# A change to a kernel

A Trainium2 kernel in raw Bass. Each change is traced through the code before it is run; then its result is given, and at the end why.

## The inputs

The reference program's inputs, by name, type and shape:

~~~text
x: float32 [8, 128, 128, 128]
L0_conv_Wq: float32 [128, 128]
L0_conv_bq: float32 [128]
L0_conv_Wk: float32 [128, 128]
L0_conv_bk: float32 [128]
L0_conv_Wv: float32 [128, 128]
L0_conv_bv: float32 [128]
L0_conv_W1: float32 [256, 128]
L0_conv_b1: float32 [256]
L0_conv_W2: float32 [128, 256]
L0_conv_b2: float32 [128]
L1_conv_w_conv1_pw: float32 [128, 128, 1, 1]
L1_conv_b_conv1_pw: float32 [128]
L1_conv_w_conv1_dw: float32 [128, 1, 3, 3]
L1_conv_b_conv1_dw: float32 [128]
L1_conv_w_conv2_g: float32 [16, 8, 3, 3]
L1_conv_b_conv2_g: float32 [16]
L1_conv_w_conv2_pw: float32 [16, 8, 1, 1]
L1_conv_b_conv2_pw: float32 [16]
L1_conv_w_conv211: float32 [16, 128, 1, 1]
L1_conv_b_conv211: float32 [16]
L1_conv_attgamma: float32 [1, 16, 1, 1]
L1_conv_ga1: float32 [1, 128, 1, 1]
L1_conv_selfb: float32 [1, 16, 128]
L1_conv_selfw: float32 [1, 16, 2304]
~~~

## The kernel

This version passes the check below. Parts that the changes do not touch are left out, as marked.

~~~python
from contextlib import ExitStack
import concourse.bass as bass
from concourse import mybir
FP32 = mybir.dt.float32
FP32R = mybir.dt.float32r
ALU = mybir.AluOpType
ACT = mybir.ActivationFunctionType
AXIS_X = mybir.AxisListType.X
C = 128
H = W = 128
GS = 8
WIN = GS * GS
HID = 256
BANK = 512
TILES_PER_IMAGE = H // GS
PAIRS = W // GS // 2
HALF = W // 2
ROWS = 16
BANDS_PER_IMAGE = H // ROWS
PAD = 2
WP = W + 2
XROWS = ROWS + 4
EROWS = ROWS + 2
CHUNK_ROWS = BANK // W
CHUNKS = ROWS // CHUNK_ROWS
PW_CHUNKS = XROWS // CHUNK_ROWS
TAPS = 9
NSET = 16
Q = CHUNKS * TAPS
PRODUCTS = 12
TAP_BUFFERS = 4
HALVES = ((0, 10), (10, 18))
VECTOR_MERGES = tuple(TAPS * j + t for j in range(CHUNKS) for t in (0, 2)) + (4, 22)
POOL_MERGES = tuple(TAPS * j + 6 for j in range(CHUNKS))
OPS = [op for q in range(Q) for op in [("product", q)] + [("merge", q - 2)] * (q - 2 in VECTOR_MERGES)]
OP_COUNT = {op: i + 1 for i, op in enumerate(OPS)}
PARTNERS = {q + 1 for q in VECTOR_MERGES + POOL_MERGES}
TERMS = [q for q in range(Q) if q not in PARTNERS]
VECTOR_TERMS = [q for q in TERMS if q not in POOL_MERGES]
TERM_SLOT = {q: q + (7 if q in POOL_MERGES else 3 if q in VECTOR_MERGES else 1) for q in TERMS}
FIRST_TERM = [min((TERM_SLOT[q], q) for q in TERMS if q // TAPS == j)[1] for j in range(CHUNKS)]
LAST_TERM = [max((TERM_SLOT[q], q) for q in TERMS if q // TAPS == j)[1] for j in range(CHUNKS)]
TERM_COUNT = {q: i + 1 for i, q in enumerate(sorted(VECTOR_TERMS, key=lambda q: (TERM_SLOT[q], q)))}
BACK_SLOTS = [TERM_SLOT[LAST_TERM[j]] + 2 for j in range(CHUNKS)]
ATT_HIGH, ATT_LOW = 23.2, 25
CONV_SLOTS = 18
COEFFICIENT_SLOT = 21
PW_SLOTS = [25, 27, 29, 31, 33]
def at_least(engine, semaphore, value):
    if isinstance(value, int) and value <= 0:
        return
    engine.wait_ge(semaphore, value)
def pipelined(engine, steps, parts, step):
    def peeled(s):
        step([s - k if 0 <= s - k < steps else None for k in range(parts)], s % 2)
    for s in range(4):
        peeled(s)
    with engine.Fori(2, steps // 2) as i:
        for s in range(2):
            step([i * 2 + (s - k) for k in range(parts)], s)
    for s in range(steps, steps + parts - 1):
        peeled(s)
def window_pair(image_rows, pair):
    return image_rows[:, :, 2 * GS * pair:2 * GS * (pair + 1)].rearrange("c h (w v) -> c w h v", w=2)
def score_window(slot, half):
    group, odd = divmod(slot, 2)
    return 4 * group + ((3, 1) if odd else (0, 2))[half]
def windows(in_window_order):
    return in_window_order.rearrange("c w (h v) -> c w h v", v=GS)
def mix_tokens(nc, x, x2, Wq, bq, Wk, bk, Wv, bv, W1, b1, W2, b2):
# ... lines 71 to 73 left out
    with ExitStack() as ctx:
        def sb(name, shape, dt=FP32):
            return ctx.enter_context(nc.sbuf_tensor(name, shape, dt))
        def bank(name, banks=1):
            return ctx.enter_context(nc.psum_tensor(name, [C, banks * BANK], FP32))
        def sem(name):
            return ctx.enter_context(nc.semaphore(name))
        raw = sb("raw", [C, 7, C])
        wT = sb("wT", [C, 7, C])
        ident = sb("ident", [C, C])
        bias_q, bias_k, bias_v, bias_2 = (sb(f"bias_{n}", [C, 1]) for n in "qkv2")
        bias_1 = sb("bias_1", [C, 2])
# ... lines 86 to 100 left out
        xo = [sb(f"xo{p}", [C, GS, W]) for p in range(2)]
        ring = [bank(f"ring{p}") for p in range(2)]
        ps_s = bank("ps_s")
        ps_ta = bank("ps_ta", 2)
        ps_w2 = bank("ps_w2", 2)
        loaded = sem("loaded")
        ident_zero, ident_ready = sem("ident_zero"), sem("ident_ready")
# ... lines 108 to 110 left out
        x_in = [sem(f"x_in{p}") for p in range(2)]
# ... lines 112 to 117 left out
        def input_count(m, p):
            return (m - p) // 2 * 16 + 16 if isinstance(m, int) else (m - p) * 8 + 16
        def half(t, h):
            return t[:, :, HALF * h:HALF * (h + 1)]
        def x_tile(n):
            first = (n % TILES_PER_IMAGE) * GS
            return x[bass.ds(n // TILES_PER_IMAGE, 1), :, bass.ds(first, GS), :].rearrange("b c h w -> (b c) h w")
        def x2_tile(n):
            first = (n % TILES_PER_IMAGE) * GS + PAD
            return x2[bass.ds(n // TILES_PER_IMAGE, 1), :, bass.ds(first, GS), :].rearrange("b c h w -> (b c) h w")
        with nc.Block() as block:
            @block.sync
            def _(sp):
# ... lines 131 to 134 left out
                for m in range(2):
                    sp.dma_start(bias_1[:, m:m + 1], b1[m * C:(m + 1) * C].rearrange("(c a) -> c a", a=1)).then_inc(loaded, 16)
                sp.dma_start(xt[0][:, :, :], x_tile(0)).then_inc(x_in[0], 16)
                sp.dma_start(xt[1][:, :, :], x_tile(1)).then_inc(x_in[1], 16)
                sp.wait_ge(zeros_ready, 1)
                for r in (0, H + PAD):
                    sp.dma_start(x2[:, :, r:r + PAD, :].rearrange("b c h w -> c b (h w)"), zero_rows[:, :, :]).then_inc(zeros_stored, 16)
                def load_and_store(n, p, uses, more=True):
                    if more:
                        sp.wait_ge(x1_ready, 2 * n + 2)
                        sp.dma_start(xt[p][:, :, :], x_tile(n + 2)).then_inc(x_in[p], 16)
                    sp.wait_ge(xo_ready, 2 * n + 2)
                    sp.dma_start(x2_tile(n), xo[p][:, :, :]).then_inc(stored[p], 16)
# ... lines 148 to 156 left out
            def _(pool):
                nc.gpsimd.memset(ident[:, :], 0.0).then_inc(ident_zero, 1)
                pool.wait_ge(ident_zero, 1)
                nc.gpsimd.affine_select(out=ident[:, :], in_=ident[:, :], compare_op=ALU.not_equal, fill=1.0, base=0,
                                        pattern=[[-1, C]], channel_multiplier=1).then_inc(ident_ready, 1)
                nc.gpsimd.memset(zero_rows[:, :, :], 0.0).then_inc(zeros_ready, 1)
                nc.gpsimd.memset(probsT[:, :, :], 0.0).then_inc(zeros_ready, 1)
            @block.tensor
            def _(pe):
                pe.wait_ge(loaded, 16 * 13)
                pe.wait_ge(ident_ready, 1)
                for i in range(7):
                    if i >= 2:
                        pe.wait_ge(wt_ready, i - 1)
                    nc.tensor.matmul(ring[i % 2][:, 0:C], raw[:, i, :], ident[:, :], is_transpose=True,
                                     start=True, stop=True).then_inc(wt_done, 1)
                pe.wait_ge(wt_ready, 7)
                def project(m, p, which):
                    if which == 0:
                        at_least(pe, x_in[p], input_count(m, p))
                    for h in range(2):
                        if which == 0 and isinstance(m, int) and m == 1:
                            pe.wait_ge(qkv_ready, 5 + h)
                        elif which == 0:
                            at_least(pe, gelu_ready, 4 * m - 5 + h)
                        else:
                            pe.wait_ge(qkv_ready, 6 * m + 1 + h)
                        nc.tensor.matmul(ring[h][:, :], wT[:, which, :], half(xt[p], h), start=True, stop=True).then_inc(qkv_done, 1)
                def values(m, p):
                    pe.wait_ge(xw_ready, m + 1)
                    for h in range(2):
                        pe.wait_ge(qkv_ready, 6 * m + 3 + h)
                        for j in range(PAIRS // 2):
                            mm = nc.tensor.matmul(ring[h][:, C * j:C * (j + 1)], xw[:, PAIRS * h + 2 * j:PAIRS * h + 2 * j + 2, :], wT[:, 2, :],
                                                  start=(j == 0), stop=(j == PAIRS // 2 - 1), skip_group_check=True)
                        mm.then_inc(qkv_done, 1)
                def window_scores(m):
                    pe.wait_ge(qkv_ready, 6 * m + 4)
                    at_least(pe, centred, m)
                    for a in range(2):
                        for j in range(PAIRS):
                            w = score_window(j, a)
                            mm = nc.tensor.matmul(ps_s[WIN * a:WIN * (a + 1), WIN * j:WIN * (j + 1)],
                                                  q_sb[:, w, :], k_sb[:, w, :],
                                                  start=(j == 0), stop=(j == PAIRS - 1), skip_group_check=True)
                    mm.then_inc(s_done, 1)
                def transpose_probs(n):
                    pe.wait_ge(probs_ready, n + 1)
                    at_least(pe, x1_ready, 2 * n - 1)
                    for g in range(PAIRS // 2):
                        mm = nc.tensor.matmul(ps_ta[:, C * g:C * (g + 1)], probs[:, 2 * g:2 * g + 2, :], ident[:, :],
                                              is_transpose=True, start=True, stop=True)
                    mm.then_inc(t_done, 1)
                def attend(n, p):
                    pe.wait_ge(probsT_ready, n + 1)
                    pe.wait_ge(qkv_ready, 6 * n + 6)
                    for h in range(2):
                        out = ps_ta[:, BANK * h:BANK * (h + 1)].rearrange("c (h w) -> c h w", h=GS)
                        for j in range(PAIRS // 2):
                            pair = h * PAIRS // 2 + j
                            mm = nc.tensor.matmul(window_pair(out, j), vT[p][:, pair, :], probsT[:, pair, :],
                                                  start=(j == 0), stop=(j == PAIRS // 2 - 1), skip_group_check=True)
                        mm.then_inc(av_done, 1)
                def mlp_up(n, front):
                    pe.wait_ge(x1_ready, 2 * n + 2)
                    for h in range(2):
                        for m in range(2):
# ... lines 224 to 229 left out
                            nc.tensor.matmul(ring[m][:, :], wT[:, 3 + m, :], x1[:, 4 * h:4 * h + 4, :],
                                             start=True, stop=True).then_inc(w1_done, 1)
                def mlp_down(n):
                    for h in range(2):
                        pe.wait_ge(gelu_ready, 4 * n + 2 + 2 * h)
                        at_least(pe, xo_ready, 2 * n - 1 + h)
                        for m in range(2):
                            mm = nc.tensor.matmul(ps_w2[:, BANK * h:BANK * (h + 1)], wT[:, 5 + m, :], hidden[:, h, m, :],
                                                  start=(m == 0), stop=(m == 1))
                        mm.then_inc(w2_done, 1)
                def step(items, p):
                    m, n = items
                    if m is not None:
                        project(m, p, 0)
                        project(m, p, 1)
                    if n is not None:
                        transpose_probs(n)
                    if m is not None:
                        values(m, p)
                    if n is not None:
                        attend(n, 1 - p)
                    if m is not None:
                        window_scores(m)
                    if n is not None:
                        mlp_up(n, m is not None)
                        mlp_down(n)
                pipelined(pe, tiles, 2, step)
            @block.scalar
            def _(act):
                act.wait_ge(loaded, 16 * 13)
                act.wait_ge(zeros_ready, 2)
                def step(items, p):
                    m, n = items
                    if m is not None:
                        at_least(act, s_done, m)
                        for i, (dst, bias) in enumerate(((q_sb, bias_q), (k_sb, bias_k))):
                            for h in range(2):
                                act.wait_ge(qkv_done, 6 * m + 2 * i + h + 1)
                                nc.scalar.activation(windows(dst[:, PAIRS * h:PAIRS * (h + 1), :]),
                                                     ring[h][:, :].rearrange("c (h w v) -> c w h v", h=GS, v=GS),
                                                     ACT.Identity, bias=bias[:, 0:1]).then_inc(qkv_ready, 1)
                    if n is not None:
                        act.wait_ge(t_done, n + 1)
                        at_least(act, av_done, 2 * n)
                        low = ps_ta[WIN:C, 0:BANK].rearrange("l (g b k) -> l g b k", b=2, k=WIN)
                        nc.scalar.activation(probsT[0:WIN, :, 0:WIN], ps_ta[0:WIN, 0:BANK].rearrange("l (j k) -> l j k", k=WIN), ACT.Copy)
                        for b in range(2):
                            a = nc.scalar.activation(probsT[WIN:C, b:PAIRS:2, WIN:C], low[:, :, 1 - b, :], ACT.Copy)
                        a.then_inc(probsT_ready, 1)
                    if m is not None:
                        for h in range(2):
                            act.wait_ge(qkv_done, 6 * m + 5 + h)
                            nc.scalar.activation(vT[p][:, 4 * h:4 * h + 4, :], ring[h][:, :].rearrange("c (h w) -> c h w", h=4),
                                                 ACT.Copy).then_inc(qkv_ready, 1)
                    if n is not None:
                        at_least(act, w2_done, 2 * n)
                        for h in range(2):
                            for i in range(2):
                                act.wait_ge(w1_done, 4 * n + 2 * h + i + 1)
                                nc.scalar.activation(hidden[:, h, i, :], ring[i][:, :], ACT.Gelu,
                                                     bias=bias_1[:, i:i + 1]).then_inc(gelu_ready, 1)
                    if m is not None:
                        act.wait_ge(centred, m + 1)
                        at_least(act, probs_ready, m)
                        nc.scalar.activation(expd[:, :, :], scores[:, :, :], ACT.Exp, scale=scale).then_inc(exp_done, 1)
                pipelined(act, tiles, 2, step)
            @block.vector
            def _(dve):
# ... lines 298 to 300 left out
                def stores_done(n, p):
                    if isinstance(n, int):
                        at_least(dve, stored[p], (n - p) // 2 * 16)
                    else:
                        dve.wait_ge(stored[p], (n - p) * 8)
                def step(items, p):
                    m, n = items
                    if m is not None:
                        dve.wait_ge(x_in[p], input_count(m, p))
                        at_least(dve, qkv_done, 6 * m)
                        nc.vector.tensor_copy(windows(xw[:, :, :]), xt[p][:, :, :].rearrange("c h (w v) -> c w h v", v=GS)).then_inc(xw_ready, 1)
                    if n is not None:
                        at_least(dve, w1_done, 4 * n)
                        at_least(dve, xo_ready, 2 * n)
                        for h in range(2):
                            dve.wait_ge(av_done, 2 * n + h + 1)
                            nc.vector.scalar_tensor_tensor(
                                out=half(x1, h), in0=ps_ta[:, BANK * h:BANK * (h + 1)].rearrange("c (h w) -> c h w", h=GS),
                                scalar=bias_v[:, 0:1], in1=half(xt[1 - p], h), op0=ALU.add, op1=ALU.add).then_inc(x1_ready, 1)
                    if m is not None:
                        s = ps_s[:, :].rearrange("k (j l) -> k j l", l=WIN)
                        dve.wait_ge(s_done, m + 1)
                        nc.vector.reduce_max(row_max[:, :], s, AXIS_X).then_inc(maxed, 1)
                        dve.wait_ge(maxed, m + 1)
                        at_least(dve, exp_done, m)
                        nc.vector.tensor_tensor(scores[:, :, :], s, row_max[:, :].unsqueeze(2).to_broadcast([C, PAIRS, WIN]),
                                                ALU.subtract).then_inc(centred, 1)
                    if n is not None:
                        stores_done(n, 1 - p)
                        for h in range(2):
                            dve.wait_ge(w2_done, 2 * n + h + 1)
                            nc.vector.scalar_tensor_tensor(
                                out=xo[1 - p][:, 4 * h:4 * h + 4, :], in0=ps_w2[:, BANK * h:BANK * (h + 1)].rearrange("c (h w) -> c h w", w=W),
                                scalar=bias_2[:, 0:1], in1=x1[:, 4 * h:4 * h + 4, :], op0=ALU.add, op1=ALU.add).then_inc(xo_ready, 1)
                    if m is not None:
                        dve.wait_ge(exp_done, m + 1)
                        nc.vector.reduce_sum(row_sum[:, :], expd[:, :, :], AXIS_X).then_inc(summed, 1)
                        dve.wait_ge(summed, m + 1)
                        nc.vector.reciprocal(row_inv[:, :], row_sum[:, :]).then_inc(inverted, 1)
                        dve.wait_ge(inverted, m + 1)
                        at_least(dve, t_done, m)
                        nc.vector.tensor_tensor(probs[:, :, :], expd[:, :, :], row_inv[:, :].unsqueeze(2).to_broadcast([C, PAIRS, WIN]),
                                                ALU.mult).then_inc(probs_ready, 1)
                pipelined(dve, tiles, 2, step)
def convolve(nc, x2, out, w_pw, b_pw, w_dw, b_dw, w_g, b_g, w_att, b_att, w_211, b_211, gamma, ga1, selfb, selfw):
    images = out.shape[0]
    bands = images * BANDS_PER_IMAGE
    SLOTS = 2 * TAPS + 1
    with ExitStack() as ctx:
        ctx.enter_context(nc.allow_non_contiguous_dma(reason="small transposed weights"))
        def sb(name, shape, dt=FP32):
            return ctx.enter_context(nc.sbuf_tensor(name, shape, dt))
        def bank(name, banks=1):
            return ctx.enter_context(nc.psum_tensor(name, [C, banks * BANK], FP32))
        def sem(name):
            return ctx.enter_context(nc.semaphore(name))
        ident = sb("ident2", [C, C])
        pw_raw = sb("pw_raw", [C, C])
        pwT = sb("pwT", [C, C])
        bias_pw, bias_dw = sb("bias_pw", [C, 1]), sb("bias_dw", [C, 1])
        dw = sb("dw", [C, TAPS])
# ... lines 362 to 371 left out
        ga_row = sb("ga_row", [C, C])
        basis = sb("basis", [C, SLOTS, C], FP32R)
        flag_top, flag_bottom = sb("flag_top", [C, bands]), sb("flag_bottom", [C, bands])
        bias_top, bias_bottom = sb("bias_top", [C, bands]), sb("bias_bottom", [C, bands])
        xin = [sb(f"xin{p}", [C, XROWS, WP]) for p in range(2)]
        e0 = [sb(f"e0_{p}", [C, XROWS, WP]) for p in range(2)]
        enh = [sb(f"enh{p}", [C, 2, EROWS, WP]) for p in range(2)]
        enh_x = sb("enh_x", [C, ROWS, W])
        tap_sb = [sb(f"tap{i}", [C, HALVES[0][1], W]) for i in range(TAP_BUFFERS)]
        h_sb = sb("h_sb", [C, BANK])
        h_up = sb("h_up", [C, BANK])
        h_prod = sb("h_prod", [C, BANK])
        att_hi = sb("att_hi", [C, BANK], FP32R)
        att_lo = sb("att_lo", [C, BANK], FP32R)
        att = [sb(f"att{p}", [C, CHUNKS, BANK], FP32R) for p in range(2)]
        products = sb("products", [C, PRODUCTS, 2, BANK])
        summedT = [sb(f"summedT{i}", [C, BANK]) for i in range(2)]
        out_sb = sb("out_sb", [C, ROWS, W])
        ps_k = [bank(f"ps_k{i}", 2) for i in range(2)]
        ps_t = [bank(f"ps_t{i}") for i in range(2)]
        ps_f = bank("ps_f")
        ps_m = bank("ps_m")
        loaded, zeroed, ident_ready = sem("loaded2"), sem("zeroed"), sem("ident_ready2")
        mask_step, setup_step, pwT_done, basis_ready = sem("mask_step"), sem("setup_step"), sem("pwT_done"), sem("basis_ready")
        flags_ready = sem("flags_ready")
        x_in = [sem(f"band_in{p}") for p in range(2)]
        pw_done, e0_ready = sem("pw_done"), sem("e0_ready")
        conv_done, h_ready, moved, h_prod_ready = sem("conv_done"), sem("h_ready"), sem("moved"), sem("h_prod_ready")
        att_done, att_hi_ready, att_lo_ready = sem("att_done"), sem("att_hi_ready"), sem("att_lo_ready")
        att_in = [sem(f"att_in{p}") for p in range(2)]
        tap_ready, dw_done, enh_ready, enh_x_ready = sem("tap_ready"), sem("dw_done"), sem("enh_ready"), sem("enh_x_ready")
        swapped = [[sem(f"swapped{p}_{h}") for h in range(2)] for p in range(2)]
        k_done, product_ready, term_done = sem("k_done"), sem("product_ready"), sem("term_done")
        pool_merged, pool_term_done = sem("pool_merged"), sem("pool_term_done")
        sum_done, sumT_ready, back_done, out_ready = sem("sum_done"), sem("sumT_ready"), sem("back_done"), sem("out_ready")
        stored = [sem(f"chunk_stored{j}") for j in range(CHUNKS)]
        LOADS = 7 + CHUNKS * 5 + CHUNKS + 4 * 2
        ring_memory = products[:, :, :, :].rearrange("c a s n -> c (a s n)")
        sw_raw = ring_memory[:, 0:2 * TAPS * C]
        basis_full = ring_memory[:, 2 * TAPS * C:2 * TAPS * C + SLOTS * C].rearrange("c (s n) -> c s n", n=C)
        def rounds(n, p, each):
            return (n - p) // 2 * each if isinstance(n, int) else (n - p) * (each // 2)
        def x_band(n):
            return x2[bass.ds(n // BANDS_PER_IMAGE, 1), :, bass.ds((n % BANDS_PER_IMAGE) * ROWS, XROWS), :].rearrange("b c h w -> (b c) h w")
        def out_chunk(n, j):
            first = (n % BANDS_PER_IMAGE) * ROWS + CHUNK_ROWS * j
            return out[bass.ds(n // BANDS_PER_IMAGE, 1), :, bass.ds(first, CHUNK_ROWS), :].rearrange("b c h w -> (b c) h w")
        with nc.Block() as block:
            @block.sync
            def _(sp):
                sp.wait_ge(zeroed, 1)
                count = [0]
                def load(dst, src):
                    sp.dma_start(dst, src).then_inc(loaded, 16)
                    count[0] += 1
                def column(v):
                    return v.rearrange("(c a) -> c a", a=1)
# ... lines 429 to 448 left out
                def swap_channels(m, p, h):
                    sp.wait_ge(enh_ready, 2 * m + h + 1)
                    lo, hi = HALVES[h]
                    for i in range(2):
                        sp.dma_start(enh[p][i:C:2, 1, lo:hi, :], enh[p][1 - i:C:2, 0, lo:hi, :]).then_inc(swapped[p][h], 16)
                def loads(m, p):
                    at_least(sp, enh_x_ready, m - 1)
                    sp.dma_start(xin[p][:, :, 1:W + 1], x_band(m)).then_inc(x_in[p], 16)
                def attention_rows(m, p):
                    sp.wait_ge(att_hi_ready, m + 1)
                    for block_row, src in ((0, att_hi), (1, att_hi), (2, att_lo), (3, att_lo)):
                        if block_row == 2:
                            sp.wait_ge(att_lo_ready, m + 1)
                        for j in range(CHUNKS):
                            sp.dma_start(att[p][32 * block_row:32 * block_row + NSET, j, :].bitcast(FP32),
                                         src[32 * j:32 * j + NSET, :].bitcast(FP32)).then_inc(att_in[p], 16)
                def store(n, j):
                    sp.wait_ge(out_ready, CHUNKS * n + j + 1)
                    sp.dma_start(out_chunk(n, j), out_sb[:, CHUNK_ROWS * j:CHUNK_ROWS * (j + 1), :]).then_inc(stored[j], 16)
                def step(items, p):
                    l, m, n, o = items
                    b = 1 - p
                    if n is not None:
                        swap_channels(n, p, 1)
                    if o is not None:
                        store(o, CHUNKS - 1)
                    if l is not None:
                        loads(l, p)
                    if n is not None:
                        store(n, 0)
                    if m is not None:
                        swap_channels(m, b, 0)
                        attention_rows(m, b)
                    if n is not None:
                        store(n, 1)
                        store(n, 2)
# ... lines 485 to 488 left out
            def _(pool):
# ... lines 490 to 500 left out
                nc.gpsimd.memset(g_mask[:, :], 1.0)
                nc.gpsimd.memset(ident[:, :], 0.0).then_inc(zeroed, 1)
                pool.wait_ge(zeroed, 1)
                nc.gpsimd.affine_select(out=ident[:, :], in_=ident[:, :], compare_op=ALU.not_equal, fill=1.0, base=0,
                                        pattern=[[-1, C]], channel_multiplier=1).then_inc(ident_ready, 1)
                nc.gpsimd.affine_select(out=g_mask[:, :], in_=g_mask[:, :], compare_op=ALU.is_ge, fill=0.0, base=0,
# ... lines 507 to 515 left out
                def add_tap(m, p, h, t):
                    lo, hi = HALVES[h]
                    add = (TAPS - 1) * h + t - 1
                    pool.wait_ge(tap_ready, 2 * TAPS * m + TAPS * h + t + 1)
                    at_least(pool, dw_done, 2 * (TAPS - 1) * m + add)
                    own = enh[p][:, 0, lo:hi, 1:W + 1]
                    nc.gpsimd.tensor_tensor(own, own, tap_sb[add % TAP_BUFFERS][:, 0:hi - lo, :], ALU.add).then_inc(dw_done, 1)
                def add_input(n, p):
                    pool.wait_ge(dw_done, 2 * (TAPS - 1) * (n + 1))
                    at_least(pool, sum_done, CHUNKS * n)
                    nc.gpsimd.tensor_tensor(enh_x[:, :, :], enh[p][:, 0, 1:ROWS + 1, 1:W + 1],
                                            xin[p][:, 2:ROWS + 2, 1:W + 1], ALU.add).then_inc(enh_x_ready, 1)
                def merge(n, index):
                    q = POOL_MERGES[index]
                    pool.wait_ge(product_ready, len(OPS) * n + OP_COUNT["product", q + 1])
                    lead = products[:, q % PRODUCTS, :, :]
                    nc.gpsimd.tensor_tensor(lead, lead, products[:, (q + 1) % PRODUCTS, :, :], ALU.add).then_inc(pool_merged, 1)
                def step(items, p):
                    l, m, n, o = items
                    b = 1 - p
                    def taps(h, first, last):
                        if m is not None:
                            for t in range(first, last):
                                add_tap(m, b, h, t)
                    if o is not None:
                        merge(o, 3)
                    taps(0, 1, 3)
                    if n is not None:
                        add_input(n, p)
                        merge(n, 0)
                    taps(0, 3, 7)
                    if n is not None:
                        merge(n, 1)
                    taps(0, 7, TAPS)
                    taps(1, 1, 4)
                    if n is not None:
                        merge(n, 2)
                    taps(1, 4, TAPS)
                pipelined(pool, bands, 4, step)
            @block.tensor
            def _(pe):
                pe.wait_ge(loaded, 16 * (LOADS))
                pe.wait_ge(ident_ready, 1)
                nc.tensor.matmul(ps_m[:, 0:C], pw_raw[:, :], ident[:, :], is_transpose=True, start=True, stop=True).then_inc(pwT_done, 1)
                pe.wait_ge(basis_ready, 1)
                def pointwise(m, p, c):
                    if c == 0:
                        pe.wait_ge(x_in[p], rounds(m, p, 16) + 16)
                        at_least(pe, att_lo_ready, m)
                    else:
                        pe.wait_ge(e0_ready, PW_CHUNKS * m + c)
                    nc.tensor.matmul(ps_m[:, :], pwT[:, :], xin[p][:, CHUNK_ROWS * c:CHUNK_ROWS * (c + 1), 1:W + 1],
                                     start=True, stop=True).then_inc(pw_done, 1)
                def group_taps(m, p, first, last):
                    for i in range(first, last):
                        t, j = divmod(i, CHUNKS)
                        if i == 0:
                            pe.wait_ge(e0_ready, PW_CHUNKS * m + PW_CHUNKS)
                        dy, dx = divmod(t, 3)
                        r = 1 + CHUNK_ROWS * j + dy
                        mm = nc.tensor.matmul(ps_m[32 * j:32 * j + 32, :], gT[:, t, :], xin[p][:, r:r + CHUNK_ROWS, dx:dx + W],
                                              start=(t == 0), stop=(t == TAPS - 1))
                        if i == TAPS * CHUNKS - 1:
                            mm.then_inc(conv_done, 1)
                def coefficients(m):
                    pe.wait_ge(h_prod_ready, m + 1)
                    nc.tensor.matmul(ps_m[:, :], attA[:, :, :], h_prod[:, :], start=True, stop=False)
                    nc.tensor.matmul(ps_m[:, :], attB[:, :, :], h_sb[:, :], start=False, stop=True).then_inc(att_done, 1)
                def basis_kernels(n, p, q):
                    j, t = divmod(q, TAPS)
                    if q >= 2:
                        pe.wait_ge(product_ready, len(OPS) * n + OP_COUNT["product", q - 2])
                    else:
                        at_least(pe, product_ready, len(OPS) * (n - 1) + OP_COUNT["product", q + Q - 2])
                    for s in range(2):
                        mm = nc.tensor.matmul(ps_k[q % 2][:, BANK * s:BANK * (s + 1)], basis[:, 2 * t + s, :], att[p][:, j, :],
                                              start=True, stop=True)
                    mm.then_inc(k_done, 1)
                def add_term(n, q):
                    j = q // TAPS
                    if q in POOL_MERGES:
                        pe.wait_ge(pool_merged, len(POOL_MERGES) * n + POOL_MERGES.index(q) + 1)
                    else:
                        kind = "merge" if q in VECTOR_MERGES else "product"
                        pe.wait_ge(product_ready, len(OPS) * n + OP_COUNT[kind, q])
                    if q == FIRST_TERM[j]:
                        at_least(pe, sumT_ready, CHUNKS * n + j - 1)
                    for s in range(2):
                        for r in range(CHUNK_ROWS):
                            mm = nc.tensor.matmul(ps_t[j % 2][:, C * r:C * (r + 1)], products[:, q % PRODUCTS, s, C * r:C * (r + 1)],
                                                  ident[:, :], is_transpose=True, start=(q == FIRST_TERM[j] and s == 0 and r == 0),
                                                  stop=False, skip_group_check=True)
                    mm.then_inc(pool_term_done if q in POOL_MERGES else term_done, 1)
                    if q == LAST_TERM[j]:
                        if j == 0:
                            pe.wait_ge(enh_x_ready, n + 1)
                        for r in range(CHUNK_ROWS):
                            mm = nc.tensor.matmul(ps_t[j % 2][:, C * r:C * (r + 1)], enh_x[:, CHUNK_ROWS * j + r, :], ident[:, :],
                                                  is_transpose=True, start=False, stop=(r == CHUNK_ROWS - 1), skip_group_check=True)
                        mm.then_inc(sum_done, 1)
                def back(n, p, j):
                    at_least(pe, out_ready, CHUNKS * n + j)
                    nc.tensor.matmul(ps_f[:, :], basis[:, SLOTS - 1, :], att[p][:, j, :], start=True, stop=False, skip_group_check=True)
                    pe.wait_ge(sumT_ready, CHUNKS * n + j + 1)
                    for r in range(CHUNK_ROWS):
                        mm = nc.tensor.matmul(ps_f[:, C * r:C * (r + 1)], summedT[j % 2][:, C * r:C * (r + 1)], ident[:, :],
                                              is_transpose=True, start=False, stop=(r == CHUNK_ROWS - 1), skip_group_check=True)
                    mm.then_inc(back_done, 1)
                def step(items, p):
                    l, m, n, o = items
                    b = 1 - p
                    for q in range(Q):
                        if n is not None and q + 2 < Q:
                            basis_kernels(n, p, q + 2)
                        elif m is not None and q + 2 >= Q:
                            if q + 2 == Q:
                                pe.wait_ge(att_in[b], rounds(m, b, 256) + 256)
                            basis_kernels(m, b, q + 2 - Q)
                        for band, parity, slot in ((o, b, q + Q), (n, p, q)):
                            if band is not None:
                                for at in sorted(TERMS, key=lambda at: (TERM_SLOT[at], at)):
                                    if TERM_SLOT[at] == slot:
                                        add_term(band, at)
                                if slot in BACK_SLOTS:
                                    back(band, parity, BACK_SLOTS.index(slot))
                        if m is not None:
                            if q < CONV_SLOTS:
                                group_taps(m, b, 2 * q, 2 * q + 2)
                            if q == COEFFICIENT_SLOT:
                                coefficients(m)
                        if l is not None and q in PW_SLOTS:
                            pointwise(l, p, PW_SLOTS.index(q))
                pipelined(pe, bands, 4, step)
            @block.scalar
            def _(act):
                act.wait_ge(flags_ready, 1)
                def e0_rows(m, p, c):
                    act.wait_ge(pw_done, PW_CHUNKS * m + c + 1)
                    if c == 0:
                        at_least(act, tap_ready, 2 * TAPS * (m - 1))
                    ps = ps_m[:, :].rearrange("c (h w) -> c h w", w=W)
                    pieces = [(0, 4, bias_pw[:, 0:1])]
                    if c == 0:
                        pieces = [(0, 2, bias_top[:, bass.ds(m, 1)]), (2, 4, bias_pw[:, 0:1])]
                    if c == PW_CHUNKS - 1:
                        pieces = [(0, 2, bias_pw[:, 0:1]), (2, 4, bias_bottom[:, bass.ds(m, 1)])]
                    for lo, hi, bias in pieces:
                        a = nc.scalar.activation(e0[p][:, CHUNK_ROWS * c + lo:CHUNK_ROWS * c + hi, 1:W + 1], ps[:, lo:hi, :],
                                                 ACT.Identity, bias=bias)
                    a.then_inc(e0_ready, 1)
                def h_rows(m):
                    act.wait_ge(conv_done, m + 1)
                    nc.scalar.activation(h_sb[:, :], ps_m[:, :], ACT.Identity, bias=bias_h[:, 0:1]).then_inc(h_ready, 1)
                def att_high(m, p):
                    act.wait_ge(att_done, m + 1)
                    if isinstance(m, int) and m == 0:
                        pass
                    else:
                        act.wait_ge(att_in[1 - p], rounds(m - 1, 1 - p, 256) + 256)
                    nc.scalar.activation(att_hi[:, :], ps_m[:, :], ACT.Identity, bias=bias_att[:, 0:1]).then_inc(att_hi_ready, 1)
                def clear_outside(m, p, h):
                    act.wait_ge(dw_done, (TAPS - 1) * (2 * m + h + 1))
                    row, flag = ((0, flag_top), (EROWS - 1, flag_bottom))[h]
                    nc.scalar.activation(enh[p][:, 0, row, 1:W + 1], enh[p][:, 0, row, 1:W + 1], ACT.Copy,
                                         scale=flag[:, bass.ds(m, 1)]).then_inc(enh_ready, 1)
                def sum_out(n, j):
                    act.wait_ge(sum_done, CHUNKS * n + j + 1)
                    at_least(act, back_done, CHUNKS * n + j - 1)
                    nc.scalar.activation(summedT[j % 2][:, :], ps_t[j % 2][:, :], ACT.Copy).then_inc(sumT_ready, 1)
                def chunk_out(n, j):
                    act.wait_ge(back_done, CHUNKS * n + j + 1)
                    at_least(act, stored[j], 16 * n)
                    nc.scalar.activation(out_sb[:, CHUNK_ROWS * j:CHUNK_ROWS * (j + 1), :],
                                         ps_f[:, :].rearrange("c (h w) -> c h w", w=W), ACT.Copy).then_inc(out_ready, 1)
                def tap_product(m, p, h, t):
                    dy, dx = divmod(t, 3)
                    lo, hi = HALVES[h]
                    src = e0[p][:, lo + dy:hi + dy, dx:dx + W]
                    if t == 0:
                        if h == 0:
                            act.wait_ge(e0_ready, PW_CHUNKS * m + PW_CHUNKS)
                            at_least(act, enh_x_ready, m - 1)
                            for swap in swapped[p]:
                                at_least(act, swap, rounds(m, p, 32))
                            at_least(act, product_ready, len(OPS) * (m - 1))
                        nc.scalar.activation(enh[p][:, 0, lo:hi, 1:W + 1], src, ACT.Identity, bias=bias_dw[:, 0:1],
                                             scale=dw[:, 0:1]).then_inc(tap_ready, 1)
                    else:
                        add = (TAPS - 1) * h + t - 1
                        at_least(act, dw_done, 2 * (TAPS - 1) * m + add + 1 - TAP_BUFFERS)
                        nc.scalar.activation(tap_sb[add % TAP_BUFFERS][:, 0:hi - lo, :], src, ACT.Copy, scale=dw[:, t:t + 1]).then_inc(tap_ready, 1)
                TIMES = ([(at, tap_product, 1, (0, t)) for t, at in enumerate((0, 0.1, 2, 3, 10, 12, 13.5, 15, 17))] +
                         [(at, tap_product, 1, (1, t)) for t, at in enumerate((19.5, 20, 21.5, 23, 25, 27.5, 29, 30.5, 32))] +
                         [(TERM_SLOT[LAST_TERM[j]] + 1, sum_out, 2, (j,)) for j in range(CHUNKS)] +
                         [(BACK_SLOTS[j] + 1, chunk_out, 2, (j,)) for j in range(CHUNKS)] +
                         [(at + 1, e0_rows, 0, (c,)) for c, at in enumerate(PW_SLOTS)] +
                         [(CONV_SLOTS + 0.5, h_rows, 1, ()), (ATT_HIGH, att_high, 1, ()),
                          (22, clear_outside, 1, (0,)), (Q + 1, clear_outside, 1, (1,))])
                def step(items, p):
                    for at, action, part, args in sorted(TIMES, key=lambda entry: entry[0] % Q):
                        k = part + (at >= Q)
                        if items[k] is not None:
                            if action in (sum_out, chunk_out, h_rows):
                                action(items[k], *args)
                            else:
                                action(items[k], (p + k) % 2, *args)
                pipelined(act, bands, 4, step)
            @block.vector
            def _(dve):
# ... lines 725 to 734 left out
                for t in range(TAPS):
                    for i in range(2):
                        for s in range(2):
                            col = 2 * TAPS * i + TAPS * (i ^ s) + t
                            nc.vector.tensor_tensor(basis_full[:, 2 * t + s, :].rearrange("n (g i) -> n g i", i=2)[:, :, i:i + 1],
                                                    by_group[:, :, col:col + 1], ga[:, :, i:i + 1], ALU.mult)
                nc.vector.tensor_tensor(basis_full[:, SLOTS - 1, :], sb_raw[:, :], ga_row[:, :], ALU.mult).then_inc(setup_step, 1)
                dve.wait_ge(setup_step, 1)
                nc.vector.tensor_copy(basis[:, :, :], basis_full[:, :, :]).then_inc(setup_step, 1)
                dve.wait_ge(setup_step, 2)
                for r in (32, 96):
                    nc.vector.tensor_tensor(basis[r:r + 32, :, :], basis_full[r:r + 32, :, :], basis[r:r + 32, :, :].bitcast(FP32),
                                            ALU.subtract)
                dve.wait_ge(pwT_done, 1)
                nc.vector.tensor_copy(pwT[:, :], ps_m[:, 0:C]).then_inc(basis_ready, 1)
                def buffer_free(n, q):
                    before, at = (n, q - PRODUCTS) if q >= PRODUCTS else (n - 1, q - PRODUCTS + Q)
                    if at in POOL_MERGES:
                        at_least(dve, pool_term_done, len(POOL_MERGES) * before + POOL_MERGES.index(at) + 1)
                    elif at in VECTOR_TERMS:
                        at_least(dve, term_done, len(VECTOR_TERMS) * before + TERM_COUNT[at])
                    elif at - 1 in POOL_MERGES:
                        at_least(dve, pool_merged, len(POOL_MERGES) * before + POOL_MERGES.index(at - 1) + 1)
                    else:
                        at_least(dve, product_ready, len(OPS) * before + OP_COUNT["merge", at - 1])
                def product(n, p, q):
                    j, t = divmod(q, TAPS)
                    dy, dx = divmod(t, 3)
                    r = CHUNK_ROWS * j + dy
                    dve.wait_ge(k_done, Q * n + q + 1)
                    buffer_free(n, q)
                    nc.vector.tensor_tensor(products[:, q % PRODUCTS, :, :].rearrange("c s (h w) -> c s h w", w=W),
                                            ps_k[q % 2][:, :].rearrange("c (s h w) -> c s h w", s=2, w=W),
                                            enh[p][:, :, r:r + CHUNK_ROWS, dx:dx + W], ALU.mult).then_inc(product_ready, 1)
                def merge(n, q):
                    dve.wait_ge(product_ready, len(OPS) * n + OP_COUNT["product", q + 1])
                    lead = products[:, q % PRODUCTS, :, :]
                    nc.vector.tensor_tensor(lead, lead, products[:, (q + 1) % PRODUCTS, :, :], ALU.add).then_inc(product_ready, 1)
                def step(items, p):
                    l, m, n, o = items
                    for q in range(Q):
                        if m is not None and q == 19:
                            dve.wait_ge(h_ready, m + 1)
                        if n is not None:
                            if q in (0, 2 * TAPS):
                                dve.wait_ge(swapped[p][q > 0], rounds(n, p, 32) + 32)
                            product(n, p, q)
                            if ("merge", q - 2) in OPS:
                                merge(n, q - 2)
                        if m is not None:
                            if q == 19:
                                nc.vector.stream_shuffle(h_up[:, :], h_sb[:, :],
                                                         [(i + NSET // 2) % 32 for i in range(32)]).then_inc(moved, 1)
                            if q == 20:
                                dve.wait_ge(moved, m + 1)
                                nc.vector.tensor_tensor(h_prod[:, :], h_sb[:, :], h_up[:, :], ALU.mult).then_inc(h_prod_ready, 1)
                            if q == ATT_LOW:
                                dve.wait_ge(att_hi_ready, m + 1)
                                nc.vector.scalar_tensor_tensor(out=att_lo[:, :], in0=ps_m[:, :], scalar=bias_att[:, 0:1],
                                                               in1=att_hi[:, :].bitcast(FP32), op0=ALU.add,
                                                               op1=ALU.subtract).then_inc(att_lo_ready, 1)
                pipelined(dve, bands, 4, step)
def build(nc, x, Wq, bq, Wk, bk, Wv, bv, W1, b1, W2, b2, w_pw, b_pw, w_dw, b_dw, w_g, b_g, w_att, b_att,
          w_211, b_211, gamma, ga1, selfb, selfw, out):
    scratch = nc.dram_tensor("layer0_out", (x.shape[0], C, H + 2 * PAD, W), FP32, kind="Internal").ap()
    mix_tokens(nc, x, scratch, Wq, bq, Wk, bk, Wv, bv, W1, b1, W2, b2)
    convolve(nc, scratch, out, w_pw, b_pw, w_dw, b_dw, w_g, b_g, w_att, b_att, w_211, b_211, gamma, ga1, selfb, selfw)
_INPUTS = ["x", "L0_conv_Wq", "L0_conv_bq", "L0_conv_Wk", "L0_conv_bk", "L0_conv_Wv", "L0_conv_bv", "L0_conv_W1",
# ... lines 803 to 805 left out
def kernel(**inputs):
    import numpy as np
    import concourse.bacc as bacc
    from concourse.bass_utils import run_bass_kernel_spmd
    nc = bacc.Bacc("TRN2", target_bir_lowering=False, num_devices=1)
    arrays, args = {}, []
    for name in _INPUTS:
        a = np.ascontiguousarray(inputs[name])
        arrays[f"in_{name}"] = a
        args.append(nc.dram_tensor(f"in_{name}", a.shape, mybir.dt.from_np(a.dtype), kind="ExternalInput").ap())
    out = nc.dram_tensor("out", inputs["x"].shape, FP32, kind="ExternalOutput").ap()
# ... lines 817 to 820 left out
~~~

## The check

Each version is built for the chip and then run in the instruction-level simulator with its race detector on. The run must end, and the outputs must be finite and agree with the reference within bounds. A version can fail by a data race, a semaphore race, a deadlock, NaN or inf, wrong values, a read of memory that it has not written, or a refusal by the build. The simulator fills memory that was never written with NaN and refuses most reads of bytes that still belong to an earlier tile.

## Change 1, to the kernel above

~~~diff
--- before.py
+++ after.py
@@ -30,22 +30,23 @@
 PRODUCTS = 12
 TAP_BUFFERS = 4
 HALVES = ((0, 10), (10, 18))
-VECTOR_MERGES = tuple(TAPS * j + t for j in range(CHUNKS) for t in (0, 2)) + (4, 22)
-POOL_MERGES = tuple(TAPS * j + 6 for j in range(CHUNKS))
+VECTOR_MERGES = (0, 2, 9, 11, 18, 20, 27, 29, 4, 22)
+POOL_MERGES = (6, 15, 24, 33)
 OPS = [op for q in range(Q) for op in [("product", q)] + [("merge", q - 2)] * (q - 2 in VECTOR_MERGES)]
 OP_COUNT = {op: i + 1 for i, op in enumerate(OPS)}
 PARTNERS = {q + 1 for q in VECTOR_MERGES + POOL_MERGES}
 TERMS = [q for q in range(Q) if q not in PARTNERS]
 VECTOR_TERMS = [q for q in TERMS if q not in POOL_MERGES]
-TERM_SLOT = {q: q + (7 if q in POOL_MERGES else 3 if q in VECTOR_MERGES else 1) for q in TERMS}
+TERM_SLOT = dict(zip(TERMS, (3, 6, 8, 13, 10, 12, 14, 16, 19, 23, 19, 21, 24, 25, 31, 28, 30, 33, 34, 37, 41, 38)))
 FIRST_TERM = [min((TERM_SLOT[q], q) for q in TERMS if q // TAPS == j)[1] for j in range(CHUNKS)]
 LAST_TERM = [max((TERM_SLOT[q], q) for q in TERMS if q // TAPS == j)[1] for j in range(CHUNKS)]
 TERM_COUNT = {q: i + 1 for i, q in enumerate(sorted(VECTOR_TERMS, key=lambda q: (TERM_SLOT[q], q)))}
-BACK_SLOTS = [TERM_SLOT[LAST_TERM[j]] + 2 for j in range(CHUNKS)]
-ATT_HIGH, ATT_LOW = 23.2, 25
-CONV_SLOTS = 18
-COEFFICIENT_SLOT = 21
-PW_SLOTS = [25, 27, 29, 31, 33]
+BACK_SLOTS = [18, 25, 36, 43]
+SHUFFLE_SLOT = 19
+ATT_HIGH, ATT_LOW = 23.3, 25
+CONV_SLOTS = [28, 28, 28, 30, 35, 37, 37, 39, 39, 40, 41, 43, 45, 46, 46, 47, 48, 54]
+COEFFICIENT_SLOT = 22
+PW_SLOTS = [17, 19, 21, 27, 29]
 def at_least(engine, semaphore, value):
     if isinstance(value, int) and value <= 0:
         return
@@ -389,7 +390,7 @@
         out_sb = sb("out_sb", [C, ROWS, W])
         ps_k = [bank(f"ps_k{i}", 2) for i in range(2)]
         ps_t = [bank(f"ps_t{i}") for i in range(2)]
-        ps_f = bank("ps_f")
+        ps_p = bank("ps_p")
         ps_m = bank("ps_m")
         loaded, zeroed, ident_ready = sem("loaded2"), sem("zeroed"), sem("ident_ready2")
         mask_step, setup_step, pwT_done, basis_ready = sem("mask_step"), sem("setup_step"), sem("pwT_done"), sem("basis_ready")
@@ -561,16 +562,15 @@
                 def pointwise(m, p, c):
                     if c == 0:
                         pe.wait_ge(x_in[p], rounds(m, p, 16) + 16)
-                        at_least(pe, att_lo_ready, m)
-                    else:
-                        pe.wait_ge(e0_ready, PW_CHUNKS * m + c)
-                    nc.tensor.matmul(ps_m[:, :], pwT[:, :], xin[p][:, CHUNK_ROWS * c:CHUNK_ROWS * (c + 1), 1:W + 1],
+                    at_least(pe, e0_ready, PW_CHUNKS * m + c)
+                    nc.tensor.matmul(ps_p[:, :], pwT[:, :], xin[p][:, CHUNK_ROWS * c:CHUNK_ROWS * (c + 1), 1:W + 1],
                                      start=True, stop=True).then_inc(pw_done, 1)
                 def group_taps(m, p, first, last):
                     for i in range(first, last):
                         t, j = divmod(i, CHUNKS)
                         if i == 0:
-                            pe.wait_ge(e0_ready, PW_CHUNKS * m + PW_CHUNKS)
+                            pe.wait_ge(x_in[p], rounds(m, p, 16) + 16)
+                            at_least(pe, att_lo_ready, m)
                         dy, dx = divmod(t, 3)
                         r = 1 + CHUNK_ROWS * j + dy
                         mm = nc.tensor.matmul(ps_m[32 * j:32 * j + 32, :], gT[:, t, :], xin[p][:, r:r + CHUNK_ROWS, dx:dx + W],
@@ -599,7 +599,7 @@
                         kind = "merge" if q in VECTOR_MERGES else "product"
                         pe.wait_ge(product_ready, len(OPS) * n + OP_COUNT[kind, q])
                     if q == FIRST_TERM[j]:
-                        at_least(pe, sumT_ready, CHUNKS * n + j - 1)
+                        at_least(pe, out_ready, CHUNKS * n + j - 1)
                     for s in range(2):
                         for r in range(CHUNK_ROWS):
                             mm = nc.tensor.matmul(ps_t[j % 2][:, C * r:C * (r + 1)], products[:, q % PRODUCTS, s, C * r:C * (r + 1)],
@@ -614,11 +614,10 @@
                                                   is_transpose=True, start=False, stop=(r == CHUNK_ROWS - 1), skip_group_check=True)
                         mm.then_inc(sum_done, 1)
                 def back(n, p, j):
-                    at_least(pe, out_ready, CHUNKS * n + j)
-                    nc.tensor.matmul(ps_f[:, :], basis[:, SLOTS - 1, :], att[p][:, j, :], start=True, stop=False, skip_group_check=True)
                     pe.wait_ge(sumT_ready, CHUNKS * n + j + 1)
+                    nc.tensor.matmul(ps_t[j % 2][:, :], basis[:, SLOTS - 1, :], att[p][:, j, :], start=True, stop=False, skip_group_check=True)
                     for r in range(CHUNK_ROWS):
-                        mm = nc.tensor.matmul(ps_f[:, C * r:C * (r + 1)], summedT[j % 2][:, C * r:C * (r + 1)], ident[:, :],
+                        mm = nc.tensor.matmul(ps_t[j % 2][:, C * r:C * (r + 1)], summedT[j % 2][:, C * r:C * (r + 1)], ident[:, :],
                                               is_transpose=True, start=False, stop=(r == CHUNK_ROWS - 1), skip_group_check=True)
                     mm.then_inc(back_done, 1)
                 def step(items, p):
@@ -638,11 +637,12 @@
                                         add_term(band, at)
                                 if slot in BACK_SLOTS:
                                     back(band, parity, BACK_SLOTS.index(slot))
-                        if m is not None:
-                            if q < CONV_SLOTS:
-                                group_taps(m, b, 2 * q, 2 * q + 2)
-                            if q == COEFFICIENT_SLOT:
-                                coefficients(m)
+                        for band, parity, slot in ((l, p, q), (m, b, q + Q)):
+                            for k, at in enumerate(CONV_SLOTS):
+                                if band is not None and at == slot:
+                                    group_taps(band, parity, 2 * k, 2 * k + 2)
+                        if m is not None and q == COEFFICIENT_SLOT:
+                            coefficients(m)
                         if l is not None and q in PW_SLOTS:
                             pointwise(l, p, PW_SLOTS.index(q))
                 pipelined(pe, bands, 4, step)
@@ -653,7 +653,7 @@
                     act.wait_ge(pw_done, PW_CHUNKS * m + c + 1)
                     if c == 0:
                         at_least(act, tap_ready, 2 * TAPS * (m - 1))
-                    ps = ps_m[:, :].rearrange("c (h w) -> c h w", w=W)
+                    ps = ps_p[:, :].rearrange("c (h w) -> c h w", w=W)
                     pieces = [(0, 4, bias_pw[:, 0:1])]
                     if c == 0:
                         pieces = [(0, 2, bias_top[:, bass.ds(m, 1)]), (2, 4, bias_pw[:, 0:1])]
@@ -686,7 +686,7 @@
                     act.wait_ge(back_done, CHUNKS * n + j + 1)
                     at_least(act, stored[j], 16 * n)
                     nc.scalar.activation(out_sb[:, CHUNK_ROWS * j:CHUNK_ROWS * (j + 1), :],
-                                         ps_f[:, :].rearrange("c (h w) -> c h w", w=W), ACT.Copy).then_inc(out_ready, 1)
+                                         ps_t[j % 2][:, :].rearrange("c (h w) -> c h w", w=W), ACT.Copy).then_inc(out_ready, 1)
                 def tap_product(m, p, h, t):
                     dy, dx = divmod(t, 3)
                     lo, hi = HALVES[h]
@@ -709,7 +709,7 @@
                          [(TERM_SLOT[LAST_TERM[j]] + 1, sum_out, 2, (j,)) for j in range(CHUNKS)] +
                          [(BACK_SLOTS[j] + 1, chunk_out, 2, (j,)) for j in range(CHUNKS)] +
                          [(at + 1, e0_rows, 0, (c,)) for c, at in enumerate(PW_SLOTS)] +
-                         [(CONV_SLOTS + 0.5, h_rows, 1, ()), (ATT_HIGH, att_high, 1, ()),
+                         [(CONV_SLOTS[-1] - Q + 0.5, h_rows, 1, ()), (ATT_HIGH, att_high, 1, ()),
                           (22, clear_outside, 1, (0,)), (Q + 1, clear_outside, 1, (1,))])
                 def step(items, p):
                     for at, action, part, args in sorted(TIMES, key=lambda entry: entry[0] % Q):
@@ -773,7 +773,7 @@
                 def step(items, p):
                     l, m, n, o = items
                     for q in range(Q):
-                        if m is not None and q == 19:
+                        if m is not None and q == SHUFFLE_SLOT:
                             dve.wait_ge(h_ready, m + 1)
                         if n is not None:
                             if q in (0, 2 * TAPS):
@@ -782,10 +782,10 @@
                             if ("merge", q - 2) in OPS:
                                 merge(n, q - 2)
                         if m is not None:
-                            if q == 19:
+                            if q == SHUFFLE_SLOT:
                                 nc.vector.stream_shuffle(h_up[:, :], h_sb[:, :],
                                                          [(i + NSET // 2) % 32 for i in range(32)]).then_inc(moved, 1)
-                            if q == 20:
+                            if q == SHUFFLE_SLOT + 1:
                                 dve.wait_ge(moved, m + 1)
                                 nc.vector.tensor_tensor(h_prod[:, :], h_sb[:, :], h_up[:, :], ALU.mult).then_inc(h_prod_ready, 1)
                             if q == ATT_LOW:
~~~

### Trace

1. Hunks in order.
 - Constants: merge tuples become literals. `TERM_SLOT`, `BACK_SLOTS`, `CONV_SLOTS` (now a list), `COEFFICIENT_SLOT` 22, `PW_SLOTS` and `ATT_HIGH` 23.3 change.
 - PSUM: `ps_f` goes, `ps_p` comes.
 - `pointwise`: writes `ps_p`; the `att_lo_ready` wait leaves it, the `e0_ready` wait covers c=0.
 - `group_taps`: i=0 waits `x_in` and `att_lo_ready`, no longer `e0_ready`.
 - `add_term`: first term waits `out_ready` instead of `sumT_ready`.
 - `back`: writes `ps_t[j % 2]` after `sumT_ready`; its `out_ready` wait goes.
 - PE step: taps of a band start in its `l` step and end in its `m` step.
 - ACT: `e0_rows` reads `ps_p`, `chunk_out` reads `ps_t`, `h_rows` sits at 18.5.
 - DVE: 19 is renamed `SHUFFLE_SLOT`.

2. Tables. The literals hold the same merges as before, so `OPS` is unchanged. TERMS has 22 entries: 0,2,4,6,8 | 9,11,13,14,15,17 | 18,20,22,24,26 | 27,29,31,32,33,35; 22 slots are given. First terms: 0, 9, 18, 27 at slots 3, 12, 21, 30. Last terms: 6, 15, 24, 33 at 13, 23, 31, 41. `CONV_SLOTS` has 18 entries of two matmuls: 36 = 9 taps × 4 chunks.

3. PSUM space: `ps_k` 4 banks, `ps_t` 2, `ps_p` 1, `ps_m` 1: eight. It fits as before.

4. Can `ps_t` be overwritten while in use? Bank 0: chunk 0 accumulates in slots 3–13, `sum_out` reads at 14, `back` writes at 18, `chunk_out` reads at 19, chunk 2 starts at 21. `back` waits `sumT_ready` 4n+j+1, so the ACT read is over. Term 18 waits `out_ready` 4n+1, which is chunk 0's read. Bank 1: 12–23, back 25, out 26, chunk 3 starts at 30 on `out_ready` 4n+2. Across bands: chunk 2's back is at 36, the next chunk 0 at 39 waits 4(n+1)-1 = 4n+3; chunk 3's back is at 43, the next chunk 1 at 48 waits 4n+4. Each covers exactly the bank's last reader. At n=0 the values -1 and 0 are skipped rightly, and no other chunk's term enters a bank between its sum and its back.

5. Accumulation in the bank: `back` opens with `start=True` over 512 columns and 128 partitions, then fp32 transposes with `start=False` add. The Trainium skill's PSUM page says the first matmul overwrites and sets the bits, and that only 1- and 2-byte transposes never accumulate. The old sum had already been copied to `summedT`. Correct.

6. Do counted semaphores still match issue order? `TERM_COUNT` sorts by slot. Band o's late vector terms 32 and 35 land at q=1 and 2, before band n's first at q=3; pool term 33 at q=5 precedes 6 at 13. Backs go 18, 25, 36, 43 and sums 14, 24, 32, 42 on ACT; both ascend with j, and o's tail comes before n's head.

7. `ps_p`: chunk c waits `e0_ready` 5m+c, the completed ACT read of the preceding chunk, including the prior band's fifth for c=0. `e0_rows` waits `pw_done` 5m+c+1. No overlap.

8. `ps_m`: taps for l begin at q=28 and wait `att_lo_ready` ≥ l, the final DVE read for band l-1 in the same step (q=25). ACT's `att_high` came before that, through `att_hi_ready`. `coefficients` at 22 stands between the m tail (q=18) and the l head (28), and waits `h_prod_ready`, hence `h_rows`. The four chunks occupy separate 32-partition quadrants, each with its own t=0 start, so the split over two steps keeps their bits. The setup transpose is guarded by `basis_ready`.

9. With `e0_ready` removed from i=0, is `gT` ready? Its producer is left out (convolve setup). PE passes `pointwise` c=1 and 2 at q=19 and 21 beforehand, which wait `e0_ready` and so ACT's `flags_ready`; `basis_ready` precedes too. No ordering is lost.

10. Is `xin[p]` reloaded while taps still read it? Load of X+2 waits `enh_x_ready` X+1, add_input(X). For X≥1 that waits `sum_done` 4X, a PE matmul at q=5 of X's n step, after X's taps ended at q=18 of the step before; the Trainium skill says matmuls complete in program order. For X=0 the wait is skipped. Then `dw_done` 16 needs taps of half 1, issued on ACT at 19.5 and later, behind `h_rows` at 18.5, which waits `conv_done`. Closed; the earlier `pointwise` likewise finds its data through `x_in`.

11. `h_sb`: `h_rows(m)` waits `conv_done`, incremented by a PE matmul after `coefficients(m-1)`, itself after DVE's `h_prod`. `att[b]` is refilled after `att_high` (PE q=22), past o's last back at q=7. Both safe.

12. Product buffers against term slots. PE iteration s first waits product s, so a product P that needs a term at slot ≥P would lock. P=12 needs term 0 at 3; 18 needs 6 at 13; 26 needs 14 at 19; 27 needs 15 at 23; 29 needs 17 at 19; 34 needs 22 at 25. Next band: P=0 (36) needs 24 at 31, P=5 (41) needs 29 at 33, P=8 (44) needs 32 at 37, P=9 (45) needs 33 at 41, P=11 (47) needs 35 at 38. All earlier. Vector merges run at DVE q+2: term 9 at 12 needs iteration 11, term 22 at 25 needs 24.

13. Cross-engine cycles. PE 17 `pointwise` waits `x_in`, whose load needs add_input(n) (PE 5, ACT 2) and `store(o, 3)` (ACT 8, PE 7). ACT 18 needs PE 17; ACT 18.5 needs `conv_done` at PE 18; PE 18's back needs ACT 14. DVE stops before product 19 for `h_ready`, while PE 18 needs only product 18. PE 21 needs ACT 19, which needs PE 18. PE 22 needs DVE 20; ACT 23.3 needs PE 22; DVE 25 needs ACT 23.3; PE 28 needs DVE 25. PE 30 needs ACT 26, needing PE 25, needing ACT 24, needing PE 23. Always backward in time.

14. Pool: term 15 (slot 23) needs merge(n,1), behind taps 3–6 (ACT up to 13.5). Term 24 (slot 31) needs merge(n,2), behind half-1 taps 1–3 (ACT 20–23) and product 25. ACT's tap at 32 needs `dw_done` 16m+12, the add after merge(n,2). ACT 15 needs 16m+3, behind add_input (PE 5) and product 7. No cycle.

15. Prologue and epilogue: l=0 runs taps k=0–4 in the first step and k=5–17 with m=0 next; with l absent the m tail still runs. `(l, p)` and `(m, b)` give one band the same parity across steps. o's slots 36–43 survive alone.

16. Forecast: no fault was found. The riskiest accesses are `back` writing into `ps_t`, closed by `sumT_ready` and `at_least(pe, out_ready, CHUNKS * n + j - 1)`, and the early taps on `ps_m`, closed by `at_least(pe, att_lo_ready, m)`. A pass is expected.

Verdict before the run: it passes the check (chance of passing: 90 in 100).

### Result

The version passed the check.

## Why change 1 passed

A near version deadlocked:

~~~text
DeadlockException: Deadlock detected!
simulate(): machine quiescent with 46 timeline(s) still parked — deadlock:
  core 0 I-1248: parked on SemWait { wait: SyncWait { sync_type: semaphore, id: 166, ant_name: Some("out_ready"), wait_mode: sem_ge_imm, wait_value: Some(1), wait_reg: None }, receive_overhead_ns: 0 }
  core 0 I-1703: parked on SemWait { wait: SyncWait { sync_type: semaphore, id: 150, ant_name: Some("tap_ready"), wait_mode: sem_ge_imm, wait_value: Some(29), wait_reg: None }, receive_overhead_ns: 8 }
[cut]
~~~

From that version to this one (the hunks that bear on the fault; 8 others are left out):

~~~diff
--- before.py
+++ after.py
@@ -38,13 +38,14 @@
 TERMS = [q for q in range(Q) if q not in PARTNERS]
 VECTOR_TERMS = [q for q in TERMS if q not in POOL_MERGES]
-TERM_SLOT = dict(zip(TERMS, (5, 8, 10, 16, 12, 14, 18, 19, 19, 23, 22, 23, 24, 27, 32, 28, 30, 36, 37, 37, 42, 39)))
+TERM_SLOT = dict(zip(TERMS, (3, 6, 8, 13, 10, 12, 14, 16, 19, 23, 19, 21, 24, 25, 31, 28, 30, 33, 34, 37, 41, 38)))
 FIRST_TERM = [min((TERM_SLOT[q], q) for q in TERMS if q // TAPS == j)[1] for j in range(CHUNKS)]
 LAST_TERM = [max((TERM_SLOT[q], q) for q in TERMS if q // TAPS == j)[1] for j in range(CHUNKS)]
 TERM_COUNT = {q: i + 1 for i, q in enumerate(sorted(VECTOR_TERMS, key=lambda q: (TERM_SLOT[q], q)))}
-BACK_SLOTS = [20, 25, 35, 46]
-ATT_HIGH, ATT_LOW = 23.2, 25
-CONV_SLOTS = [1, 2, 3, 3, 4, 4, 5, 7, 9, 10, 11, 12, 12, 13, 13, 15, 18, 19]
-COEFFICIENT_SLOT = 21
-PW_SLOTS = [25, 28, 29, 31, 33]
+BACK_SLOTS = [18, 25, 36, 43]
+SHUFFLE_SLOT = 19
+ATT_HIGH, ATT_LOW = 23.3, 25
+CONV_SLOTS = [28, 28, 28, 30, 35, 37, 37, 39, 39, 40, 41, 43, 45, 46, 46, 47, 48, 54]
+COEFFICIENT_SLOT = 22
+PW_SLOTS = [17, 19, 21, 27, 29]
 def at_least(engine, semaphore, value):
     if isinstance(value, int) and value <= 0:
@@ -639,10 +638,10 @@
                                 if slot in BACK_SLOTS:
                                     back(band, parity, BACK_SLOTS.index(slot))
-                        if m is not None:
+                        for band, parity, slot in ((l, p, q), (m, b, q + Q)):
                             for k, at in enumerate(CONV_SLOTS):
-                                if at == q:
-                                    group_taps(m, b, 2 * k, 2 * k + 2)
-                            if q == COEFFICIENT_SLOT:
-                                coefficients(m)
+                                if band is not None and at == slot:
+                                    group_taps(band, parity, 2 * k, 2 * k + 2)
+                        if m is not None and q == COEFFICIENT_SLOT:
+                            coefficients(m)
                         if l is not None and q in PW_SLOTS:
                             pointwise(l, p, PW_SLOTS.index(q))
@@ -711,5 +710,5 @@
                          [(BACK_SLOTS[j] + 1, chunk_out, 2, (j,)) for j in range(CHUNKS)] +
                          [(at + 1, e0_rows, 0, (c,)) for c, at in enumerate(PW_SLOTS)] +
-                         [(CONV_SLOTS[-1] + 0.5, h_rows, 1, ()), (ATT_HIGH, att_high, 1, ()),
+                         [(CONV_SLOTS[-1] - Q + 0.5, h_rows, 1, ()), (ATT_HIGH, att_high, 1, ()),
                           (22, clear_outside, 1, (0,)), (Q + 1, clear_outside, 1, (1,))])
                 def step(items, p):
@@ -775,5 +774,5 @@
                     l, m, n, o = items
                     for q in range(Q):
-                        if m is not None and q == 19:
+                        if m is not None and q == SHUFFLE_SLOT:
                             dve.wait_ge(h_ready, m + 1)
                         if n is not None:
~~~

The easiest thing to break was the hand-over of band m's `ps_m` taps to `h_rows`. At iteration q, PE first issues `basis_kernels(n, p, q + 2)`, which waits for product q. DVE takes `dve.wait_ge(h_ready, m + 1)` before product 19. So band m's last taps must leave PE by q=18. `CONV_SLOTS` ends in 54 = 36 + 18 and `SHUFFLE_SLOT = 19`, so they leave in the last slot that works, with none to spare. The passing kernel before the change ended at q=17.

The near version's `CONV_SLOTS` ended in 19. There PE q=19 waits for product 19, DVE waits for `h_ready`, ACT's `h_rows` waits for `conv_done`, and that increment comes later in the same PE iteration. The loop first closes with m=1, n=0.

The message fits but cuts those waits. `tap_ready` 29 is Pool's `add_tap` for m=1, h=1, t=1. ACT would issue that tap at 20, behind `h_rows` at 19.5. `out_ready` 1 is likely SP's `store(0, 0)`, fed by `chunk_out` at 21. Both are victims. The deciding rule, each engine issuing in order behind its waits, is read from the code.

The trace in hindsight. The forecast was right. Step 13 decided it: "DVE stops before product 19 for `h_ready`, while PE 18 needs only product 18" is exactly the margin the near version lost. Step 12 supplies the premise that PE iteration s first waits for product s. Step 9 rested partly on left-out lines for the setup of `gT` and says so. The pass settles, for the simulator, the reuse of `ps_t` in steps 4 and 5 and the early taps on `ps_m` in step 8; no run on a chip is shown.

To carry over. When matmuls are moved between slots of a software pipeline, compare the last producer's slot with the consumer engine's stall slot, counting the wait that PE takes at the head of that same slot; equal slots deadlock here.
